# A change to a kernel

A Trainium2 kernel in raw Bass. Each change is traced through the code before it is run; then its result is given, and at the end why.

## The inputs

From the reference program:

~~~python
kernel_name = 'mk_sandwich_d1_jaxref_r8_7156fe'
_drawn_inputs = setup_inputs
def setup_inputs(seed: int=0):
    np.random.seed(seed)
    _w = jnp.asarray
    def _L0_attn_setup():
        import jax, jax.numpy as jnp
        import numpy as np
        N_EMBD = 128
        N_HEAD = 16
        HEAD_SIZE = 64
        LN_EPS = 0.001
        key = jax.random.key(seed)
        ks = jax.random.split(key, 7)
        B, S, D, H, E = (4, 256, N_EMBD, N_HEAD, HEAD_SIZE)
        x = jax.random.normal(ks[0], (B, S, D), dtype=jnp.float32)
        scale = 1.0 / np.sqrt(D)
        Wq = jax.random.normal(ks[1], (H, D, E), dtype=jnp.float32) * scale
        Wk = jax.random.normal(ks[2], (H, D, E), dtype=jnp.float32) * scale
        Wv = jax.random.normal(ks[3], (H, D, E), dtype=jnp.float32) * scale
        Wo = jax.random.normal(ks[4], (H * E, D), dtype=jnp.float32) * scale
        gamma = jnp.ones((D,), dtype=jnp.float32)
        beta = jnp.zeros((D,), dtype=jnp.float32)
        return {'x': x, 'Wq': Wq, 'Wk': Wk, 'Wv': Wv, 'Wo': Wo, 'gamma': gamma, 'beta': beta}
    _L0_attn_in = _L0_attn_setup()
    def _L0_ffn_setup():
        import jax, jax.numpy as jnp
        import numpy as np
        S, B, H, F, E, K = (256, 4, 128, 512, 8, 2)
        key = jax.random.key(seed)
        k1, k2, k3, k4 = jax.random.split(key, 4)
        scale_h = 1.0 / np.sqrt(H)
        scale_f = 1.0 / np.sqrt(F)
        return {'x': jax.random.normal(k1, (S, B, H), dtype=jnp.float32), 'router_w': jax.random.normal(k2, (H, E), dtype=jnp.float32) * scale_h, 'w1': jax.random.normal(k3, (E, H, F), dtype=jnp.float32) * scale_h, 'w2': jax.random.normal(k4, (E, F, H), dtype=jnp.float32) * scale_f}
    _L0_ffn_in = _L0_ffn_setup()
    _d = {'L0_attn_x': _L0_attn_in['x'], 'L0_attn_Wq': _L0_attn_in['Wq'], 'L0_attn_Wk': _L0_attn_in['Wk'], 'L0_attn_Wv': _L0_attn_in['Wv'], 'L0_attn_Wo': _L0_attn_in['Wo'], 'L0_attn_gamma': _L0_attn_in['gamma'], 'L0_attn_beta': _L0_attn_in['beta'], 'L0_ffn_router_w': _L0_ffn_in['router_w'], 'L0_ffn_w1': _L0_ffn_in['w1'], 'L0_ffn_w2': _L0_ffn_in['w2']}
    _x0 = _d['L0_attn_x']
    _d['L0_attn_x'] = jax.random.normal(jax.random.fold_in(jax.random.key(seed), 1), (16, 256, 128), dtype=_x0.dtype)
    del _x0
    return _d
def setup_inputs(seed=0):
    import zlib
    import numpy as np
    out = dict(_drawn_inputs(seed))
    spreads = {'L0_attn_gamma': (1.0, 0.2), 'L0_attn_beta': (0.0, 0.1)}
    factors = {}
    for name, (base, spread) in spreads.items():
        noise = np.random.default_rng([zlib.crc32(name.encode()), seed]).standard_normal(out[name].shape)
        drawn = base * np.exp(spread * noise) if base else spread * noise
        out[name] = jnp.asarray(drawn.astype(out[name].dtype))
    for name, factor in factors.items():
        out[name] = (out[name] * factor).astype(out[name].dtype)
    return out
~~~

## The kernel

This version passes the check below. Parts that the changes do not touch are left out, as marked.

~~~python
from contextlib import ExitStack
import concourse.bass as bass
from concourse import mybir
ALU = mybir.AluOpType
ACT = mybir.ActivationFunctionType
F32 = mybir.dt.float32
F32R = mybir.dt.float32r
BF16 = mybir.dt.bfloat16
U32 = mybir.dt.uint32
I32 = mybir.dt.int32
AX_X = mybir.AxisListType.X
P = 128
# ... lines 13 to 15 left out
def sandwich_kernel(nc, x, wq, wk, wv, wo, gamma, beta, router_w, w1, w2, out):
    B, S, D = x.shape
    H, _, E = wq.shape
    NE, _, F = w1.shape
    T = S // P
    NP = H // 2
    NF = F // P
    NT = B * T
    GT = 4
# ... lines 25 to 43 stand in the diff
        def sb(name, shape, dt=F32):
            return ctx.enter_context(nc.sbuf_tensor(name, shape, dt))
# ... lines 46 to 48 left out
        def sem(name):
            if name not in sems:
                sems[name] = ctx.enter_context(nc.semaphore(name))
            return sems[name]
        wqk_in = sb("wqk_in", [P, 2, H * E])
        wqk_hi = sb("wqk_hi", [P, 2, H * E], F32R)
        wqk_lo = sb("wqk_lo", [P, 2, H * E], F32R)
        wv_in = sb("wv_in", [P, H * E])
        wv_hi = sb("wv_hi", [P, H * E], F32R)
# ... lines 58 to 60 left out
        w1_hi = sb("w1_hi", [P, NE, F], F32R)
        w1_lo = sb("w1_lo", [P, NE, F], F32R)
# ... lines 63 to 66 left out
        ident = sb("ident", [P, P])
# ... lines 68 to 80 left out
        v_sb = sb("v_sb", [P, T, H * E])
# ... lines 82 to 112 left out
        before = sb("before", [P, 2 * T * NE])
# ... lines 114 to 118 left out
        ids = sb("ids", [P, K, T])
        base0 = sb("base0", [P, NE])
# ... lines 121 to 127 stand in the diff
        cnt_i = sb("cnt_i", [1, NE], I32)
        n_tiles = sb("n_tiles", [1, NE])
        ends = sb("ends", [1, NE])
        over = sb("over", [1, LATE, NE])
        over_n = sb("over_n", [1, LATE, NE])
        upto = sb("upto", [1, NE + 1])
        early = sb("early", [1, NE + 1])
        left = sb("left", [1, NE])
        skip = sb("skip", [1, NE])
        first_row = sb("first_row", [1, 1])
        tile_e = sb("tile_e", [1, LATE])
        tile_s = sb("tile_s", [1, LATE])
        tile_r = sb("tile_r", [1, LATE])
# ... lines 141 to 154 stand in the diff
        PT1, O = PT1O[:, 0:S], PT1O[:, S:2 * S]
        LATE_Q, EARLY_Q = slice(0, S), slice(S, S + P)
# ... lines 157 to 162 left out
        pt0_sb, pt1_sb = sem("pt0_sb"), sem("pt1_sb")
        pv_mm, o_sb = sem("pv_mm"), sem("o_sb")
        got_ld = [sem(f"got_ld{k}") for k in range(RING)]
        back_st = [sem(f"back_st{k}") for k in range(RING)]
# ... lines 167 to 170 left out
        wk_ld = [sem(f"wk_ld{g}") for g in range(2)]
        w1_in_f, w1_hi_f, w1_lo_f = (w[:].rearrange("p e f -> p (e f)") for w in (w1_in, w1_hi, w1_lo))
# ... lines 173 to 179 stand in the diff
        LAG = 2
        def over_batches(body):
# ... lines 182 to 187 left out
        def there(b, back=0):
# ... lines 189 to 201 left out
        def at(b, n, size):
            return slice(b * n, b * n + size) if isinstance(b, int) else bass.ds(b * n, size)
        @block.sync
        def _(sp):
            sp.dma_start(x_in[:], x_tiles[0]).then_inc(sem("x_in_ld"), 16)
            def load_qk(g):
                hs = slice(8 * g, 8 * g + 8)
                for i, (src, loaded) in enumerate(((wq, wq_ld[g]), (wk, wk_ld[g]))):
                    sp.dma_start(wqk_in[:, i, half_cols(g)].rearrange("p (h e) -> p h e", h=8),
                                 src[hs].rearrange("h d e -> d h e")).then_inc(loaded, 16)
# ... lines 212 to 215 left out
            sp.dma_start(wo_sb[:], wo.rearrange("(c p) d -> p c d", p=P)).then_inc(sem("wo_ld"), 16)
# ... lines 217 to 221 left out
            sp.dma_start(rw_sb[:], router_w).then_inc(sem("ffn_ld"), 16)
            def expert_weights(b):
                if b == 0:
                    sp.dma_start(w1_in[:], w1.rearrange("e d f -> d e f")).then_inc(sem("w1_ld"), 16)
                if b == 1:
                    for e in range(NE):
# ... lines 228 to 235 stand in the diff
                    sp.dma_start(x_in[:], x_tiles[b + 1]).then_inc(sem("x_in_ld"), 16)
                if there(b, 1):
                    if there(b, 2):
                        sp.wait_ge(sem("x1_done"), b - 1)
                    sp.dma_start(x_res[:], x_tiles[b - 1]).then_inc(sem("x_res_ld"), 16)
                if isinstance(b, int) and b < 2:
                    expert_weights(b)
            def table_values(row, largest, why):
# ... lines 244 to 277 stand in the diff
            for g in range(4):
                load_results(g)
            for g in range(NG + 2):
                if g + 4 < NG:
                    sp.wait_ge(sem("z_sum"), g + 1)
                    load_results(g + 4)
                if g >= 2:
                    sp.wait_ge(sem("y_out_done"), g - 1)
                    sp.dma_start(out_groups[g - 2], y_out[:, g % 2]).then_inc(out_st[g % 2], 16)
            for k in range(2):
                sp.wait_ge(out_st[k], 16 * (NG // 2))
        @block.tensor
        def _(pe):
            mm = nc.tensor.matmul
            def x_transpose(b):
                pe.wait_ge(sem("xn_done"), b + 1)
                for t in range(T):
                    last = nc.tensor.transpose(M[:, t * P:(t + 1) * P], xn[:, t, :], ident[:])
                last.then_inc(sem("xt_mm"), 1)
            pe.wait_ge(sem("ident_ok"), 1)
            x_transpose(0)
            def product3(dst, a_hi, a_lo, b_hi, b_lo, start=True):
                mm(dst, a_hi, b_hi, start=start, stop=False, skip_group_check=True)
                mm(dst, a_hi, b_lo, start=False, stop=False, skip_group_check=True)
                return mm(dst, a_lo, b_hi, start=False, stop=True, skip_group_check=True)
            def qk_proj(c):
                cs = slice(c * P, (c + 1) * P)
                for i in range(2):
                    last = product3(M[:, i * S:(i + 1) * S], wqk_hi[:, i, cs], wqk_lo[:, i, cs],
# ... lines 307 to 355 left out
            def batch(b):
                for j in range(NP):
# ... lines 358 to 430 left out
                    if there(b):
                        pe.wait_ge(nrm, 2 * p + 2)
                        if not (first and j == 0):
                            pe.wait_ge(pt0_sb, p)
# ... lines 435 to 441 left out
            def rows_before(r, dst, fresh):
                pe.wait_ge(sem("sel_ok"), r + 1)
                groups = [(0, [(earlier, 0)]), (1, [(earlier, 1), (ones_bf, 0)]), (2, [(ones_bf, 0), (ones_bf, 1)])]
                for g, terms in groups:
                    for n, (lhs, t) in enumerate(terms):
# ... lines 447 to 454 stand in the diff
                return list(nc.values_load_multi_w_load_instructions(
# ... lines 456 to 530 stand in the diff
                    pe.wait_ge(sem("zn_done"), g - 3)
                for r in range(K):
                    last = mm(sum_bank[g % 4][:], ident[:], zz[:, g % 4, r].rearrange("p t d -> p (t d)"),
                              start=(r == 0), stop=(r == K - 1))
                last.then_inc(sem("z_sum"), 1)
        @block.vector
        def _(dve):
            v = nc.vector
            def stats(kind, src, tiles, done):
                for t in range(tiles):
                    last = v.bn_stats(stat[kind][:, t, :], src[:, t, :])
                return last
            def moments(kind, tiles):
                for t in range(tiles):
                    last = v.bn_aggr(mv[kind][:, t, :], stat[kind][:, t, :])
                return last
            def normalise(kind, dst, src, tiles):
                for t in range(tiles):
                    last = v.tensor_scalar(dst[:, t, :], src[:, t, :], mv[kind][:, t, 0:1], rstd[kind][:, t:t + 1],
# ... lines 550 to 590 left out
            def batch(b):
                for j in range(NP):
# ... lines 593 to 643 left out
                    if is_last(b) and j == NP - 1:
                        begin_tiles()
# ... lines 646 to 652 stand in the diff
                if j == 0:
                    rows = x1[:, at(r, T, T), :]
# ... lines 655 to 657 left out
                    dve.drain()
                    moments("f", T).then_inc(sem("mv_f"), 1)
                if j == 1:
                    rows = x1[:, at(r, T, T), :]
# ... lines 662 to 732 left out
            def first_norm(b):
                dve.wait_ge(sem("rstd_a"), b + 1)
                normalise("a", z1, att, T).then_inc(sem("z1_done"), 1)
                if is_last(b):
                    dve.drain()
                    v.tensor_tensor(z2[:], z1[:], gamma_t[:], ALU.mult)
                    dve.drain()
                    v.tensor_tensor(z2[:], z2[:], beta_t[:], ALU.add).then_inc(sem("z2_done"), 1)
# ... lines 741 to 743 left out
            def finish(b):
                dve.wait_ge(sem("rstd_z"), b + 1)
                normalise("z", z3, z2, T).then_inc(sem("z3_done"), 1)
                if is_last(b):
                    dve.drain()
                    dve.wait_ge(sem("x_res_ld"), 16 * B)
                    v.tensor_tensor(x1[:, at(b, T, T), :], x_res[:], z3[:], ALU.add).then_inc(sem("x1_done"), 1)
            dve.wait_ge(sem("consts_ok"), 1)
            v.tensor_copy(base[:], base0[:])
            def count_tiles(round_up):
                v.tensor_tensor(cnt_f[:], base[0:1, :], base0[0:1, :], ALU.subtract)
# ... lines 755 to 761 stand in the diff
                v.tensor_tensor_scan(ends[:], ones_row[:], per_expert[:], 0.0, ALU.mult, ALU.add)
                dve.drain()
                v.tensor_tensor(over[:, 0:n], ends[:].unsqueeze(1).broadcast_to([1, n, NE]),
                                tile_no[:, 0:n].unsqueeze(2).broadcast_to([1, n, NE]), ALU.is_le)
            def skips(n):
                v.tensor_tensor(over_n[:, 0:n], over[:, 0:n], skip[:].unsqueeze(1).broadcast_to([1, n, NE]), ALU.mult)
# ... lines 768 to 774 stand in the diff
                if j == 0:
                    v.memset(expert_of[:], 0)
# ... lines 777 to 780 left out
                    to_float()
                if j == 2:
# ... lines 783 to 798 stand in the diff
                if step > 5:
                    return
# ... lines 801 to 807 stand in the diff
                    v.tensor_tensor(left[:], n_tiles[:], early[:, 0:NE], ALU.subtract)
                if step == 2:
                    spans(LATE, left)
                    v.tensor_tensor(skip[:], early[:, 1:NE + 1], early[:, 0:NE], ALU.subtract)
# ... lines 812 to 854 stand in the diff
                    dve.wait_ge(sem("z_sum"), g + 1)
                    for t in range(GT):
                        v.bn_stats(stat[o][:, t, :], sum_bank[g % 4][:, t * D:(t + 1) * D])
                    dve.drain()
# ... lines 859 to 877 left out
        def _(act):
# ... lines 879 to 914 left out
            def batch(b):
                for j in range(NP):
                    p = NP * b + j
                    first = isinstance(b, int) and b == 0
# ... lines 919 to 932 left out
                    if there(b, 2) and j == 2:
                        act.wait_ge(sem("xfT_mm"), b - 1)
                        a.activation(xfT[:], M[:, 0:S], ACT.Copy).then_inc(sem("xfT_sb"), 1)
                    if done:
                        o_copy(p - 1)
                    if there(b, 2):
# ... lines 939 to 941 left out
                        if j == (6 if there(b) else 5):
                            if there(b, 3):
                                act.wait_ge(sem("sent_st"), 16 * K * T * (b - 2))
                            for k in range(K):
                                q = a.activation(rec[k][:, :, 0:D], xf[:], ACT.Copy)
                            q.then_inc(sem("rec_ok"), 1)
# ... lines 948 to 989 stand in the diff
                if g >= 2:
                    act.wait_ge(sem("y_out_done"), g - 1)
                for t in range(GT):
# ... lines 993 to 996 left out
        def _(pool):
# ... lines 998 to 1004 left out
            q.affine_select(out=ident[:], in_=ident[:], compare_op=ALU.not_equal, fill=1.0, base=0,
                            pattern=[[-1, P]], channel_multiplier=1).then_inc(sem("ident_ok"), 1)
            pool.wait_ge(sem("ident_ok"), 1)
            q.tensor_copy(ident_bf[:], ident[:])
            q.affine_select(out=mask[:], in_=mask[:], compare_op=ALU.is_ge, fill=MASKED, base=0,
                            pattern=[[0, 2], [-1, P]], channel_multiplier=1).then_inc(sem("mask_ok"), 1)
            def inverse_root(kind, tiles, eps, n):
                pool.wait_ge(sem(f"mv_{kind}"), n)
                q.tensor_tensor(ve[kind][:, 0:tiles], mv[kind][:, 0:tiles, 1], eps[:, 0:tiles], ALU.add)\
                    .then_inc(sem(f"ve_{kind}"), 1)
                pool.wait_ge(sem(f"ve_{kind}"), n)
                q.tensor_tensor(rstd[kind][:, 0:tiles], ve[kind][:, 0:tiles], half[:, 0:tiles], ALU.pow)\
                    .then_inc(sem(f"rstd_{kind}"), 1)
# ... lines 1018 to 1029 left out
                   allow_small_or_imprecise_dtypes=True)
            q.iota(tile_no[:], pattern=[[1, TILES]], base=0, channel_multiplier=0,
                   allow_small_or_imprecise_dtypes=True).then_inc(sem("iota_ok"), 1)
# ... lines 1033 to 1039 stand in the diff
            q.tensor_copy(xn_res[:], xn[:]).then_inc(sem("xn_kept"), 1)
            def tail(b):
                if not is_last(b):
# ... lines 1043 to 1045 left out
                if not is_last(b):
                    pool.wait_ge(sem("z1_done"), b + 1)
                    q.tensor_tensor(z2[:], z1[:], gamma_t[:], ALU.mult).then_inc(sem("z_g"), 1)
                    pool.wait_ge(sem("z_g"), b + 1)
                    q.tensor_tensor(z2[:], z2[:], beta_t[:], ALU.add).then_inc(sem("z2_done"), 1)
            def tail_end(b):
                inverse_root("z", T, ln_eps, b + 1)
                if not is_last(b):
                    pool.wait_ge(sem("z3_done"), b + 1)
                    pool.wait_ge(sem("x_res_ld"), 16 * b + 16)
                    q.tensor_tensor(x1[:, at(b, T, T), :], x_res[:], z3[:], ALU.add).then_inc(sem("x1_done"), 1)
            def send(r, choices=range(K)):
# ... lines 1058 to 1060 left out
                for k in choices:
                    for t in range(T):
                        q.indirect_dma_start(sent, bass.IndirectOffsetOnAxis(ap=slot[:, k, t:t + 1], axis=0),
                                             rec[k][:, t, :], None).then_inc(sem("sent_st"), 16)
# ... lines 1065 to 1072 stand in the diff
            def split_w1(b, first):
                if not (isinstance(b, int) and 1 <= b <= W1_BATCHES):
# ... lines 1075 to 1077 left out
                for j in range(first, min(first + 3, NP)):
                    n = NP * (b - 1) + j
                    cs = slice(n * W1_SLICE, (n + 1) * W1_SLICE)
                    pool.wait_ge(qk_mm, NP * b + j + 2)
                    q.tensor_copy(w1_hi_f[:, cs], w1_in_f[:, cs]).then_inc(sem("w1_h"), 1)
                    pool.wait_ge(sem("w1_h"), n + 1)
                    q.tensor_tensor(w1_lo_f[:, cs], w1_in_f[:, cs], w1_hi_f[:, cs].bitcast(F32), ALU.subtract)\
                        .then_inc(sem("w1_ok"), 1)
            def batch(b):
                if there(b, 2) and there(b, 1):
                    inverse_root("f", T, ln_eps, b - 1)
                if there(b) and there(b, -1):
                    inverse_root("x", T, ln_eps, b + 2)
                if there(b) and there(b, 1):
# ... lines 1092 to 1094 left out
                    tail_end(b - 1)
                    split_w1(b, 6)
# ... lines 1097 to 1122 stand in the diff
                q.tensor_tensor(ve[o][:], mv[o][:, :, 1], ln_eps[:], ALU.add).then_inc(sem("ve_o"), 1)
                pool.wait_ge(sem("ve_o"), g + 1)
# ... lines 1125 to 1136 left out
        args.append(nc.dram_tensor(name, a.shape, mybir.dt.from_np(a.dtype), kind="ExternalInput").ap())
# ... lines 1138 to 1141 left out
~~~

## The check

Each version is built for the chip and then run in the instruction-level simulator with its race detector on. The run must end, and the outputs must be finite and agree with the reference within bounds. A version can fail by a data race, a semaphore race, a deadlock, NaN or inf, wrong values, a read of memory that it has not written, or a refusal by the build. The simulator fills memory that was never written with NaN and refuses most reads of bytes that still belong to an earlier tile.

## Change 1, to the kernel above

~~~diff
--- before.py
+++ after.py
@@ -25,19 +25,21 @@
     NG = NT // GT
     N = NT * P
     K = 2
-    CAP = N + P
-    TILES = K * NT + NE
-    RING = 8
-    EARLY = 3 * RING
+    ROWS = 2 * P
+    CAP = N + ROWS
+    TILES = K * N // ROWS + NE - 1
+    RING = 4
+    EARLY = 4 * RING
     LATE = TILES - EARLY
-    assert EARLY <= K * T * (B - 3) - NE
+    LOOP_END = TILES // RING * RING
+    assert EARLY * ROWS <= K * T * (B - 3) * P - NE * (ROWS - 1)
     REC = D + 4
     C_ID, C_GATE = D, D + 1
-    SPARE = NE + TILES - K * NT
-    assert (D, E, T, NP, F) == (P, P // 2, 2, 8, 512) and NT % GT == 0 and TILES % RING == 0
+    UNUSED = TILES - K * N // ROWS
+    assert (D, E, T, NP, F) == (P, P // 2, 2, 8, 512) and NT % GT == 0
     x_tiles = x.rearrange("b (t p) d -> b p t d", p=P)
     sent = nc.dram_tensor("sent_rows", ((NE + 1) * CAP, REC), F32, kind="Internal").ap()
-    back = nc.dram_tensor("expert_rows", (K * N + SPARE * P, D), F32, kind="Internal").ap()
+    back = nc.dram_tensor("expert_rows", (K * N + ROWS, D), F32, kind="Internal").ap()
     back_groups = back[0:K * N, :].rearrange("(r g k p) d -> r g p k d", r=K, k=GT, p=P)
     out_groups = out.rearrange("b (t p) d -> p (b t) d", p=P).rearrange("p (g k) d -> g p k d", k=GT)
     with ExitStack() as ctx:
@@ -121,7 +123,7 @@
         base = sb("base", [P, NE])
         earlier = sb("earlier", [P, P], BF16)
         ones_bf = sb("ones_bf", [P, P], BF16)
-        pad_rec = sb("pad_rec", [P, SPARE, REC])
+        pad_rec = sb("pad_rec", [P, 2, REC])
         tile_no = sb("tile_no", [1, TILES])
         ones_row = sb("ones_row", [1, NE])
         cnt_f = sb("cnt_f", [1, NE])
@@ -141,14 +143,13 @@
         expert_of = sb("expert_of", [1, TILES + RING], I32)
         row_of = sb("row_of", [1, TILES], I32)
         pad_row = sb("pad_row", [1, NE], I32)
-        got = sb("got", [P, RING, REC])
-        gT_hi = sb("gT_hi", [P, 2, P], F32R)
-        gT_lo = sb("gT_lo", [P, 2, P], F32R)
-        hid = sb("hid", [P, 2, F])
-        hidT = sb("hidT", [P, 2, F])
-        yo = v_sb[:].rearrange("p t c -> p (t c)")[:, 0:RING * D].rearrange("p (k d) -> p k d", k=RING)
+        got = sb("got", [P, RING, 2, REC])
+        gT = wv_hi[:].rearrange("p (s i r) -> p s i r", s=2, i=2)
+        w1_e = wqk_hi[:].rearrange("p i c -> p (i c)").rearrange("p (s i f) -> p s i f", s=2, i=2)
+        hidT = sb("hidT", [P, 2, NF, ROWS])
+        yo = v_sb[:].rearrange("p t c -> p (t c)")[:, 0:RING * ROWS].rearrange("p (k t d) -> p k t d", k=RING, t=2)
         zz = w1_in[:].rearrange("p e f -> p (e f)").rearrange("p (s r k d) -> p s r k d", s=4, r=K, k=GT)
-        zn = hid[:].rearrange("p s (k d) -> p s k d", k=GT)
+        zn = hidT[:, 0].rearrange("p c r -> p (c r)").rearrange("p (s k d) -> p s k d", s=2, k=GT)
         y_out = sb("y_out", [P, 2, GT, D])
         SC = [ctx.enter_context(nc.psum_tensor(f"SC{n}", [P, 2, 512], F32)) for n in range(2)]
         PT0, PT1O, M, A = (bank(n) for n in ("PT0", "PT1O", "M", "A"))
@@ -173,7 +174,7 @@
         W1_BATCHES = 2
         W1_SLICE = NE * F // (NP * W1_BATCHES)
         block = ctx.enter_context(nc.Block())
-        up_bank, out_bank, rows_bank = (SC[0][:, 0], SC[0][:, 1]), (SC[1][:, 1], A), SC[1][:, 0]
+        out_bank, rows_bank = A[:, 0:2 * D], PT0[:, 0:ROWS]
         sum_bank = (SC[0][:, 0], SC[0][:, 1], SC[1][:, 0], SC[1][:, 1])
         def before_out(attending):
             return (A[:, T * D:] if attending else O)[:, 0:(T + 1) * NE]
@@ -228,8 +229,9 @@
                         sp.dma_start(w2_sb[:, e], w2[e].rearrange("(c p) d -> p c d", p=P))\
                             .then_inc(sem("ffn_ld"), 16)
                     sp.wait_ge(sem("pad_ok"), 1)
-                    sp.dma_start(sent[NE * CAP:NE * CAP + (SPARE - NE) * P, :].rearrange("(k p) c -> p k c", p=P),
-                                 pad_rec[:, NE:, :]).then_inc(sem("spare_st"), 16)
+                    for k in range(UNUSED):
+                        rows = sent[NE * CAP + k * ROWS:NE * CAP + (k + 1) * ROWS, :]
+                        sp.dma_start(rows.rearrange("(t p) c -> p t c", p=P), pad_rec[:]).then_inc(sem("spare_st"), 16)
             def batch(b):
                 if there(b, -1) and there(b):
                     sp.wait_ge(sem("xn_done"), b + 1)
@@ -244,34 +246,37 @@
                 return nc.values_load_multi_w_load_instructions(
                     row, engines=[mybir.EngineType.SP], min_val=0, max_val=largest,
                     skip_runtime_bounds_check_because=why)[1]
-            def load_tiles(it, first):
-                rows = table_values(row_of[0:1, at(it, RING, RING)], NE * CAP + (SPARE - NE) * P,
-                                    "a tile's rows are in its expert's region or the spare tiles after the last")
-                for k in range(RING):
-                    if not first:
-                        sp.wait_ge(back_st[k], 16 * it)
-                    sp.dma_start(got[:, k, :], sent[bass.ds(rows[k], P), :]).then_inc(got_ld[k], 16)
+            def load_tiles(it, n=RING):
+                rows = table_values(row_of[0:1, at(it, RING, n)], NE * CAP + (UNUSED - 1) * ROWS,
+                                    "a tile's rows are in its expert's region or the unused tiles' after the last")
+                for k in range(n):
+                    if not (isinstance(it, int) and it == 0):
+                        sp.wait_ge(back_st[k], 32 * it)
+                    sp.dma_start(got[:, k], sent[bass.ds(rows[k], ROWS), :].rearrange("(t p) c -> p t c", p=P))\
+                        .then_inc(got_ld[k], 16)
             def batch_and_early(b):
                 if isinstance(b, int) and b == B:
                     sp.wait_ge(sem("early_ok"), 1)
                     sp.wait_ge(sem("sent_st"), 16 * K * T * (B - 3))
-                    load_tiles(0, True)
+                    load_tiles(0)
                 batch(b)
             over_batches(batch_and_early)(sp)
-            load_tiles(1, False)
-            load_tiles(2, False)
+            for it in range(1, EARLY // RING):
+                load_tiles(it)
             sp.wait_ge(sem("pads_known"), 1)
-            rows = table_values(pad_row[0:1, :], NE * CAP - P, "an expert gets N rows at most, its region has CAP")
+            rows = table_values(pad_row[0:1, :], NE * CAP - ROWS, "an expert gets N rows at most, its region has CAP")
             for e in range(NE // 2):
-                sp.dma_start(sent[bass.ds(rows[e], P), :], pad_rec[:, e, :]).then_inc(sem("pad_st"), 16)
+                sp.dma_start(sent[bass.ds(rows[e], ROWS), :].rearrange("(t p) c -> p t c", p=P), pad_rec[:])\
+                    .then_inc(sem("pad_st"), 16)
             sp.wait_ge(sem("sent_st"), 16 * K * NT)
             sp.wait_ge(sem("pad_st"), 16 * NE)
-            sp.wait_ge(sem("spare_st"), 16)
+            sp.wait_ge(sem("spare_st"), 16 * UNUSED)
             sp.wait_ge(sem("table_ok"), 1)
             with sp.Fori(EARLY // RING, TILES // RING) as it:
-                load_tiles(it, False)
+                load_tiles(it)
+            load_tiles(TILES // RING, TILES - LOOP_END)
             for k in range(RING):
-                sp.wait_ge(back_st[k], 16 * (TILES // RING))
+                sp.wait_ge(back_st[k], 32 * (TILES // RING + (k < TILES - LOOP_END)))
             def load_results(g):
                 for r in range(K):
                     sp.dma_start(zz[:, g % 4, r], back_groups[r, g]).then_inc(zz_ld[g % 4], 16)
@@ -447,8 +452,6 @@
                         last = mm(dst[:, g * NE:(g + 1) * NE], lhs[:], sel_bf[:, t, :],
                                   start=(fresh and g == 0), stop=(n == len(terms) - 1), skip_group_check=True)
                 last.then_inc(sem("before_mm"), 1)
-            w1h = w1_hi[:].rearrange("p e f -> p (e f)")
-            w1l = w1_lo[:].rearrange("p e f -> p (e f)")
             w2f = w2_sb[:].rearrange("p e c d -> p (e c d)")
             assert F == NF * D
             def experts(first, n):
@@ -456,75 +459,75 @@
                     expert_of[0:1, at(first, 1, n)], engines=[mybir.EngineType.PE], min_val=0,
                     max_val=(NE - 1) * F,
                     skip_runtime_bounds_check_because="the table's entries are clamped to the last expert")[1])
-            def rows_T(n, k, it, first):
+            def rows_T(n, k, it, dst):
                 pe.wait_ge(got_ld[k], 16 * (it + 1))
-                if not first:
+                if not (isinstance(n, int) and n < 2):
                     pe.wait_ge(sem("g_split"), n)
-                nc.tensor.transpose(rows_bank[:, 0:P], got[:, k, 0:D], ident[:]).then_inc(sem("gT_mm"), 1)
-            def up(n, k, e, first):
+                for t in range(2):
+                    last = nc.tensor.transpose(dst[:, t * P:(t + 1) * P], got[:, k, t, 0:D], ident[:])
+                last.then_inc(sem("gT_mm"), 1)
+            def up(n, s):
+                pe.wait_ge(sem("w1_e"), n + 1)
                 pe.wait_ge(sem("g_split"), n + 1)
-                if not first:
-                    pe.wait_ge(sem("gelu"), n - 1)
-                c = bass.ds(e, F)
-                product3(up_bank[k % 2][:, :], gT_hi[:, k % 2, :], gT_lo[:, k % 2, :], w1h[:, c], w1l[:, c])\
-                    .then_inc(sem("up_mm"), 1)
-            def hidden_T(n, k, first):
-                pe.wait_ge(sem("gelu"), n + 1)
-                if not first:
-                    pe.wait_ge(sem("hidT_sb"), n)
+                if not (isinstance(n, int) and n < 2):
+                    pe.wait_ge(sem("gelu"), 2 * n - 2)
                 for c in range(NF):
-                    last = nc.tensor.transpose(PT0[:, c * P:(c + 1) * P], hid[:, k % 2, c * P:(c + 1) * P], ident[:])
-                last.then_inc(sem("hidT_mm"), 1)
-            def down(n, k, e, first):
-                pe.wait_ge(sem("hidT_sb"), n + 1)
-                if first:
+                    fs = slice(c * P, (c + 1) * P)
+                    last = product3(SC[s][:, c // 2, c % 2 * ROWS:(c % 2 + 1) * ROWS],
+                                    w1_e[:, s, 0, fs], w1_e[:, s, 1, fs], gT[:, s, 0, :], gT[:, s, 1, :],
+                                    start=(c % 2 == 0))
+                    if c % 2 == 1:
+                        last.then_inc(sem("up_mm"), 1)
+            def down(n, s, e):
+                pe.wait_ge(sem("gelu"), 2 * n + 2)
+                if isinstance(n, int) and n == 0:
                     pe.wait_ge(sem("att_done"), B)
                 else:
-                    pe.wait_ge(sem("yo_done"), n - 1)
+                    pe.wait_ge(sem("yo_done"), n)
                 w2_e = w2f[:, bass.ds(e, F)]
-                for c in range(NF):
-                    last = mm(out_bank[k % 2][:, 0:D], hidT[:, k % 2, c * P:(c + 1) * P],
-                              w2_e[:, c * D:(c + 1) * D], start=(c == 0), stop=(c == NF - 1))
+                for t in range(2):
+                    for c in range(NF):
+                        last = mm(out_bank[:, t * D:(t + 1) * D], hidT[:, s, c, t * P:(t + 1) * P],
+                                  w2_e[:, c * D:(c + 1) * D], start=(t == 0 and c == 0), stop=(c == NF - 1),
+                                  skip_group_check=True)
                 last.then_inc(sem("out_mm"), 1)
-            def tile_step(it, k, e):
+            def ahead_step(it, k):
                 n = it * RING + k
-                first, last = isinstance(n, int) and n == 0, isinstance(n, int) and n == TILES - 1
-                hidden_T(n, k, first)
-                if not last:
-                    up(n + 1, (k + 1) % RING, e[k + 2], first)
+                if not (isinstance(n, int) and n + 1 >= TILES):
+                    up(n + 1, (k + 1) % 2)
+                if isinstance(n, int) and n == 0:
+                    pe.wait_ge(pt0_sb, NP * B)
                 if not (isinstance(n, int) and n + 2 >= TILES):
-                    rows_T(n + 2, (k + 2) % RING, it + (k + 2) // RING, False)
-                if not first:
-                    down(n - 1, (k - 1) % RING, e[k], isinstance(n, int) and n <= 2)
-                if last:
-                    down(n, k, e[k + 1], False)
-            def ring(it):
-                e = experts(it * RING, RING + 2)
-                for k in range(RING):
-                    tile_step(it, k, e)
+                    rows_T(n + 2, (k + 2) % RING, it + (k + 2) // RING, rows_bank)
+            def ring(it, n=RING):
+                e = experts(it * RING, n)
+                for k in range(n):
+                    ahead_step(it, k)
+                    down(it * RING + k, k % 2, e[k])
             offsets = []
             def begin_tiles():
                 pe.wait_ge(sem("w1_ok"), NP * W1_BATCHES)
                 pe.wait_ge(sem("ffn_ld"), 16 * (NE + 1))
                 pe.wait_ge(sem("early_ok"), 1)
                 pe.wait_ge(exp_done[1], NP * B)
-                rows_T(0, 0, 0, True)
-                rows_T(1, 1, 0, False)
-                up(0, 0, experts(0, 2)[1], True)
+                rows_T(0, 0, 0, SC[1][:, 0, 0:ROWS])
+                rows_T(1, 1, 0, SC[1][:, 1, 0:ROWS])
+                up(0, 0)
             def epilogue_tile(b, j):
+                n = (b - B) * RING + j // 2
                 if j == 0:
-                    offsets[:] = experts((b - B) * RING, RING + 2)
-                tile_step(b - B, j, offsets)
+                    offsets[:] = experts((b - B) * RING, RING)
+                if j % 2 == 0:
+                    ahead_step(b - B, j // 2)
+                else:
+                    down(n, j // 2 % 2, offsets[j // 2])
             over_batches(batch)(pe)
-            e = experts(EARLY - RING, RING + 1)
-            for k in range(RING):
-                if k == RING - 1:
-                    pe.wait_ge(sem("table_ok"), 1)
-                    e += experts(EARLY + 1, 1)
-                tile_step(EARLY // RING - 1, k, e)
-            with pe.Fori(EARLY // RING, TILES // RING - 1) as it:
+            for it in range(2, EARLY // RING):
                 ring(it)
-            ring(TILES // RING - 1)
+            pe.wait_ge(sem("table_ok"), 1)
+            with pe.Fori(EARLY // RING, TILES // RING) as it:
+                ring(it)
+            ring(TILES // RING, TILES - LOOP_END)
             for g in range(NG):
                 pe.wait_ge(zz_ld[g % 4], 16 * K * (g // 4 + 1))
                 if g >= 4:
@@ -646,7 +649,10 @@
                     if not there(b):
                         if b == B + 1 and j == NP - 1:
                             late_table(0)
-                        tile_step((b - B) * RING + j, j)
+                        if j == 0:
+                            w1_at[:] = experts((b - B) * RING + 2, RING)
+                        if j % 2 == 0:
+                            tile_step((b - B) * RING + j // 2, j // 2, w1_at[j // 2])
             def over_e(a):
                 return a.unsqueeze(2).broadcast_to([P, T, NE])
             def router(r, j):
@@ -755,7 +761,7 @@
                 dve.drain()
                 v.tensor_scalar(cnt_i[:], cnt_f[:], float(round_up), None, ALU.add)
             def to_float():
-                v.tensor_scalar(cnt_i[:], cnt_i[:], P.bit_length() - 1, None, ALU.logical_shift_right)
+                v.tensor_scalar(cnt_i[:], cnt_i[:], ROWS.bit_length() - 1, None, ALU.logical_shift_right)
                 dve.drain()
                 v.tensor_copy(n_tiles[:], cnt_i[:])
             def spans(n, per_expert):
@@ -768,7 +774,7 @@
                 v.tensor_reduce(tile_e[:, 0:n], over[:, 0:n], AX_X, ALU.add)
             def offsets(first, n):
                 v.tensor_reduce(tile_s[:, 0:n], over_n[:, 0:n], AX_X, ALU.add)
-                v.tensor_scalar(expert_of[:, first + 1:first + 1 + n], tile_e[:, 0:n], float(NE - 1), float(F),
+                v.tensor_scalar(expert_of[:, first:first + n], tile_e[:, 0:n], float(NE - 1), float(F),
                                 ALU.min, ALU.mult)
             def early_table(j):
                 dve.drain()
@@ -783,16 +789,16 @@
                     spans(EARLY, n_tiles)
                 if j == 3:
                     v.tensor_scalar(upto[:, 1:NE + 1], ends[:], float(EARLY), None, ALU.min)
-                    v.tensor_scalar(skip[:], n_tiles[:], -float(P), float(CAP), ALU.mult, ALU.add)
+                    v.tensor_scalar(skip[:], n_tiles[:], -float(ROWS), float(CAP), ALU.mult, ALU.add)
                     dve.drain()
                     v.tensor_tensor(early[:, 0:NE], upto[:, 1:NE + 1], upto[:, 0:NE], ALU.subtract)
                     skips(EARLY)
                 if j == 4:
                     offsets(0, EARLY)
                 if j == 5:
-                    v.scalar_tensor_tensor(tile_r[:, 0:EARLY], tile_no[:, 0:EARLY], float(P), tile_s[:, 0:EARLY],
+                    v.scalar_tensor_tensor(tile_r[:, 0:EARLY], tile_no[:, 0:EARLY], float(ROWS), tile_s[:, 0:EARLY],
                                            ALU.mult, ALU.add)
-                    v.tensor_scalar(first_row[:], early[:, 0:1], float(P), None, ALU.mult)
+                    v.tensor_scalar(first_row[:], early[:, 0:1], float(ROWS), None, ALU.mult)
                     dve.drain()
                     v.tensor_copy(row_of[:, 0:EARLY], tile_r[:, 0:EARLY]).then_inc(sem("early_ok"), 1)
             def late_table(step):
@@ -801,7 +807,7 @@
                 dve.drain()
                 if step == 0:
                     v.tensor_copy(pad_row[:], base[0:1, :]).then_inc(sem("pads_known"), 1)
-                    count_tiles(P - 1)
+                    count_tiles(ROWS - 1)
                 if step == 1:
                     to_float()
                     dve.drain()
@@ -812,43 +818,57 @@
                 if step == 3:
                     v.tensor_tensor(skip[:], skip[:], left[:], ALU.subtract)
                     dve.drain()
-                    v.tensor_scalar(skip[:], skip[:], float(P), float(CAP), ALU.mult, ALU.add)
+                    v.tensor_scalar(skip[:], skip[:], float(ROWS), float(CAP), ALU.mult, ALU.add)
                     dve.drain()
                     skips(LATE)
                 if step == 4:
                     offsets(EARLY, LATE)
                 if step == 5:
-                    v.scalar_tensor_tensor(tile_r[:], tile_no[:, 0:LATE], float(P), tile_s[:], ALU.mult, ALU.add)
+                    v.scalar_tensor_tensor(tile_r[:], tile_no[:, 0:LATE], float(ROWS), tile_s[:], ALU.mult, ALU.add)
                     dve.drain()
                     v.tensor_scalar(row_of[:, EARLY:TILES], tile_r[:], first_row[:], None, ALU.add)\
                         .then_inc(sem("table_ok"), 1)
-            def split_rows(n, k):
+            def experts(first, n):
+                return list(nc.values_load_multi_w_load_instructions(
+                    expert_of[0:1, at(first, 1, n)], engines=[mybir.EngineType.DVE], min_val=0,
+                    max_val=(NE - 1) * F,
+                    skip_runtime_bounds_check_because="the table's entries are clamped to the last expert")[1])
+            w1_at = []
+            def expert_weights(s, e):
+                v.tensor_copy(w1_e[:, s, 0, :], w1_hi_f[:, bass.ds(e, F)])
+                v.tensor_copy(w1_e[:, s, 1, :], w1_lo_f[:, bass.ds(e, F)]).then_inc(sem("w1_e"), 1)
+            def split_rows(n, s, src):
                 dve.wait_ge(sem("gT_mm"), n + 1)
-                v.tensor_copy(gT_hi[:, k % 2, :], rows_bank[:, 0:P]).then_inc(sem("g_h"), 1)
+                v.tensor_copy(gT[:, s, 0, :], src).then_inc(sem("g_h"), 1)
                 dve.wait_ge(sem("g_h"), n + 1)
-                v.tensor_tensor(gT_lo[:, k % 2, :], rows_bank[:, 0:P], gT_hi[:, k % 2, :].bitcast(F32),
-                                ALU.subtract).then_inc(sem("g_split"), 1)
+                v.tensor_tensor(gT[:, s, 1, :], src, gT[:, s, 0, :].bitcast(F32), ALU.subtract)\
+                    .then_inc(sem("g_split"), 1)
             def begin_tiles():
-                split_rows(0, 0)
-                split_rows(1, 1)
-            def tile_step(n, k):
-                dve.wait_ge(sem("hidT_mm"), n + 1)
-                if not (isinstance(n, int) and n < 2):
-                    dve.wait_ge(sem("out_mm"), n - 1)
-                v.tensor_copy(hidT[:, k % 2, :], PT0[:]).then_inc(sem("hidT_sb"), 1)
-                if not (isinstance(n, int) and n + 2 >= TILES):
-                    if isinstance(n, int) and n == 0:
-                        dve.wait_ge(sem("up_mm"), 1)
-                    split_rows(n + 2, k)
+                e = experts(0, 2)
+                for n in range(2):
+                    expert_weights(n, e[n])
+                    split_rows(n, n, SC[1][:, n, 0:ROWS])
+            def tile_step(n, k, e):
+                dve.wait_ge(sem("up_mm"), 2 * n + 2)
+                expert_weights(k % 2, e)
+                split_rows(n + 2, k % 2, rows_bank)
             over_batches(batch)(dve)
-            for k in range(RING):
-                tile_step(EARLY - RING + k, k)
-                late_table(k + 1)
-            with dve.Fori(EARLY // RING, TILES // RING - 1) as it:
+            for first in range(2 * RING, EARLY, RING):
+                if first + RING == EARLY:
+                    for step in range(4, 6):
+                        late_table(step)
+                    dve.drain()
+                e = experts(first + 2, RING)
                 for k in range(RING):
-                    tile_step(it * RING + k, k)
-            for k in range(RING):
-                tile_step(TILES - RING + k, k)
+                    tile_step(first + k, k, e[k])
+                    if first == 2 * RING and k < 3:
+                        late_table(k + 1)
+            with dve.Fori(EARLY // RING, TILES // RING) as it:
+                e = experts(it * RING + 2, RING)
+                for k in range(RING):
+                    tile_step(it * RING + k, k, e[k])
+            e = experts(LOOP_END + 2, 1)
+            tile_step(LOOP_END, 0, e[0])
             for g in range(NG + 2):
                 if g < NG:
                     o = f"o{g % 2}"
@@ -948,42 +968,49 @@
                     if there(b) and (j < NP - 2 or there(b, -1)):
                         qk_copy(p + 2)
                     if is_last(b) and j == NP - 1:
-                        gelu(0, 0, True)
+                        gelu(0, 0)
                     if not there(b):
-                        tile_step(b - B, j)
-            def gelu(n, k, first):
-                act.wait_ge(sem("up_mm"), n + 1)
-                if not first:
-                    act.wait_ge(sem("hidT_mm"), n - 1)
-                a.activation(hid[:, k % 2, :], up_bank[k % 2][:], ACT.Gelu_apprx_tanh).then_inc(sem("gelu"), 1)
+                        n = (b - B) * RING + j // 2
+                        if j % 2 == 0:
+                            gelu(n + 1, (j // 2 + 1) % 2)
+                        else:
+                            gated(n, j // 2, b - B)
+            def gelu(n, s):
+                for u in range(2):
+                    act.wait_ge(sem("up_mm"), 2 * n + u + 1)
+                    if not (isinstance(n, int) and n < 2):
+                        act.wait_ge(sem("out_mm"), n - 1)
+                    a.activation(hidT[:, s, 2 * u:2 * u + 2, :].rearrange("p c r -> p (c r)"), SC[s][:, u, :],
+                                 ACT.Gelu_apprx_tanh).then_inc(sem("gelu"), 1)
             def gated(n, k, it):
                 act.wait_ge(sem("out_mm"), n + 1)
                 if not (isinstance(it, int) and it == 0):
-                    act.wait_ge(back_st[k], 16 * it)
-                a.activation(yo[:, k, :], out_bank[k % 2][:, 0:D], ACT.Copy, scale=got[:, k, C_GATE:C_GATE + 1])\
-                    .then_inc(sem("yo_done"), 1)
+                    act.wait_ge(back_st[k], 32 * it)
+                for t in range(2):
+                    last = a.activation(yo[:, k, t, :], out_bank[:, t * D:(t + 1) * D], ACT.Copy,
+                                        scale=got[:, k, t, C_GATE:C_GATE + 1])
+                last.then_inc(sem("yo_done"), 1)
             def tile_step(it, k):
                 n = it * RING + k
-                if not (isinstance(n, int) and n == TILES - 1):
-                    gelu(n + 1, (k + 1) % RING, isinstance(n, int) and n == 0)
-                if not (isinstance(n, int) and n == 0):
-                    gated(n - 1, (k - 1) % RING, it if k else it - 1)
-                if isinstance(n, int) and n == TILES - 1:
-                    gated(n, k, it)
+                if not (isinstance(n, int) and n + 1 >= TILES):
+                    gelu(n + 1, (k + 1) % 2)
+                gated(n, k, it)
             over_batches(batch)(act)
             act.wait_ge(sem("pads_known"), 1)
             rows = nc.values_load_multi_w_load_instructions(
-                pad_row[0:1, :], engines=[mybir.EngineType.Activation], min_val=0, max_val=NE * CAP - P,
+                pad_row[0:1, :], engines=[mybir.EngineType.Activation], min_val=0, max_val=NE * CAP - ROWS,
                 skip_runtime_bounds_check_because="an expert gets N rows at most, its region has CAP")[1]
             for e in range(NE // 2, NE):
-                nc.scalar.dma_start(sent[bass.ds(rows[e], P), :], pad_rec[:, e, :]).then_inc(sem("pad_st"), 16)
-            for k in range(RING):
-                tile_step(EARLY // RING - 1, k)
-            with act.Fori(EARLY // RING, TILES // RING - 1) as it:
+                nc.scalar.dma_start(sent[bass.ds(rows[e], ROWS), :].rearrange("(t p) c -> p t c", p=P), pad_rec[:])\
+                    .then_inc(sem("pad_st"), 16)
+            for it in range(2, EARLY // RING):
                 for k in range(RING):
                     tile_step(it, k)
-            for k in range(RING):
-                tile_step(TILES // RING - 1, k)
+            with act.Fori(EARLY // RING, TILES // RING) as it:
+                for k in range(RING):
+                    tile_step(it, k)
+            for k in range(TILES - LOOP_END):
+                tile_step(TILES // RING, k)
             for g in range(NG):
                 h = g % 2
                 act.wait_ge(sem("shift_ok"), g + 1)
@@ -1033,7 +1060,7 @@
             pool.wait_ge(sem("iota_ok"), 1)
             q.affine_select(out=earlier[:], in_=earlier[:], compare_op=ALU.is_gt, fill=0.0, base=0,
                             pattern=[[1, P]], channel_multiplier=-1).then_inc(sem("consts_ok"), 1)
-            q.iota(pad_rec[:, :, C_ID].bitcast(I32), pattern=[[P, SPARE]], base=K * N, channel_multiplier=1)\
+            q.iota(pad_rec[:, :, C_ID].bitcast(I32), pattern=[[P, 2]], base=K * N, channel_multiplier=1)\
                 .then_inc(sem("pad_ok"), 1)
             pool.wait_ge(sem("gb_ld"), 16 * 2 * T)
             pool.wait_ge(sem("xn_done"), 1)
@@ -1065,8 +1092,10 @@
             def store(n, k):
                 pool.wait_ge(sem("yo_done"), n + 1)
                 q.sem_inc(sem("store_turn"), 1)
-                q.indirect_dma_start(back, bass.IndirectOffsetOnAxis(ap=got[:, k, C_ID:C_ID + 1].bitcast(I32), axis=0),
-                                     yo[:, k, :], None).then_inc(back_st[k], 16)
+                for t in range(2):
+                    q.indirect_dma_start(
+                        back, bass.IndirectOffsetOnAxis(ap=got[:, k, t, C_ID:C_ID + 1].bitcast(I32), axis=0),
+                        yo[:, k, t, :], None).then_inc(back_st[k], 16)
             def stores(first, n):
                 for m in range(first, n):
                     store(m, m % RING)
@@ -1097,26 +1126,26 @@
                 if isinstance(b, int) and b == B:
                     send(B - 3, [0])
                     tail(B - 1)
-                    stores(0, 1)
                     send(B - 3, [1])
                     tail_end(B - 1)
-                    stores(1, 4)
+                    stores(0, 2)
                     inverse_root("f", T, ln_eps, B)
-                    stores(4, 7)
+                    stores(2, 3)
                 elif isinstance(b, int) and b == B + 1:
-                    stores(7, 8)
+                    stores(3, 4)
                     send(B - 2, [0])
-                    stores(8, 10)
+                    stores(4, 5)
                     send(B - 2, [1])
-                    stores(10, 14)
+                    stores(5, 7)
                     send(B - 1)
                 elif there(b, 2) and not is_last(b):
                     send(b - 2)
             over_batches(batch)(pool)
-            stores(14, 2 * RING)
-            with pool.Fori(2, TILES // RING) as it:
+            stores(7, EARLY)
+            with pool.Fori(EARLY // RING, TILES // RING) as it:
                 for k in range(RING):
                     store(it * RING + k, k)
+            stores(LOOP_END, TILES)
             for g in range(NG):
                 o = f"o{g % 2}"
                 pool.wait_ge(sem("mv_o"), g + 1)
~~~

### Trace

**Step 1, the hunks in order.**
- Constants: with B=16, NE=8, N=4096, the new values are ROWS=256, CAP=4352, TILES=39, RING=4, EARLY=16, LATE=23, LOOP_END=36, UNUSED=7. `back` shrinks to 8192+256 rows.
- Buffers: `pad_rec` has two blocks. `got` gains a half index. `gT` lies in `wv_hi`, `w1_e` in `wqk_hi`. `hid` is gone and `zn` lies in `hidT[:, 0]`.
- PSUM: `out_bank` is A[:, 0:256], `rows_bank` is PT0[:, 0:256], and up uses both banks of SC[s].
- SP: loads of 256 rows, `back_st` counted by 32, seven spare stores.
- PE: no hidden transpose; `ahead_step`, `down`, and a three-tile remainder.
- DVE: table indices lose their +1; it now loads expert offsets and copies weights into `w1_e`.
- ACT: `gelu` writes `hidT` in two halves; `gated` writes two halves.
- Pool: two scatters per tile and a new order of stores.

**Step 2, sizes.** The assert needs 16·256=4096 ≤ 6656−2040=4616, which holds. `w1_e` needs 2·2·512=2048 columns and `wqk_hi` has 2·1024. `gT` needs 2·2·256=1024 and `wv_hi` has 1024. `yo` needs 4·256=1024 columns, as before. `zn` needs 2·4·128=1024 and one `hidT` slot has 4·256. Tiles used are at least 32 and at most 39, so at most seven are unused, and they fit the extra region of `sent`.

**Step 3, are the table indices consistent?** `expert_of[:, first:first + n]` now puts tile n at entry n. PE reads `experts(it * RING, n)`: entries 0..3, 4..7, and so on, finally 36..38. DVE reads two ahead: `begin_tiles` 0..1, the epilogue 2..5 and 6..9, then 10..13. Before first=12 it runs late steps 4 and 5 and a drain, then reads 14..17, whose last two come from the late table. The loop reads 18..37, and `experts(LOOP_END + 2, 1)` reads 38. Late writes to 16..38 do not touch entries read earlier. PE waits `table_ok` before 16. The indices agree.

**Step 4, up through SC.** For tile n, s = n%2, since RING is even. `start=(c % 2 == 0)` clears the bank's bits; chunk c odd starts without it and finds clear bits, so it overwrites, as the Trainium skill's written-bit rule on the PSUM page gives. `up_mm` rises by 2 per tile. `gelu(n)` half u waits 2n+u+1 and reads bank u; while half 0 reads bank 0, PE may write bank 1, and these are separate banks. Reuse: `up(n)` waits `gelu` ≥ 2n−2, exactly both halves of tile n−2. Columns 0:256 and 256:512 match `hidT[:, s, 2u:2u+2]`.

**Step 5, first trips.** `rows_T(0)` and `rows_T(1)` go to the two banks of SC[1] after `exp_done[1]` reaches NP·B. `up(0)` writes SC[0]. `up(1)` writes SC[1] only after `g_split` ≥ 2, so DVE has read both transposes. `rows_T(2)` writes PT0 after `pt0_sb` ≥ NP·B and `g_split` ≥ 2.

**Step 6, weight and row slots.** DVE `tile_step(n)` waits `up_mm` ≥ 2n+2, then overwrites slot s for tile n+2; PE completes matmuls in order, so tile n's reads are over. PE waits `w1_e` ≥ n+1 and `g_split` ≥ n+1. The first `expert_weights` has no wait of its own, neither for `w1_ok` nor for projection reads of `wqk_hi`. Pool finishes those splits in batches 1 and 2, and DVE has since waited on Pool's `rstd` signals, which follow in Pool order. The last projection is consumed by `qk_copy(p + 2)` at j=5, while this copy stands at j=7; DVE's waits there are among lines left out.

**Step 7, down and its bank.** One start at t=0, c=0 clears bank A; t=1 finds clear bits in its own columns. `down(n)` waits `yo_done` ≥ n, so ACT has read tile n−1. `down(0)` waits `att_done` ≥ B. `gelu(n)` waits `out_mm` ≥ n−1 before overwriting `hidT` slot s. In the epilogue `before_out(False)` uses O, so A is not shared with it.

**Step 8, ring and remainder.** Each store adds 32 to `back_st[k]`. `load_tiles(it)` and `gated` wait 32·it, the full total of all earlier stores into that slot, and no later store can begin first. The loop covers it=4..8. At n=35, `rows_T(37)` uses slot 1 and waits 160, met by `load_tiles(9, 3)`. At n=36 PE issues `up(37)` and `rows_T(38)`; n=37 issues `up(38)`; n=38 only `down`. ACT and DVE give the same last counts: 39 splits, 78 gelus. Pool stores 0..6, 7..15, 16..35, 36..38. SP's final waits are 320 for slots 0..2 and 288 for slot 3.

**Step 9, can the shorter ring lock the epilogue?** `rows_T(n+2)` needs tile n−2 stored. `rows_T(4)`, in PE's j=4 of batch B, needs store 0, which Pool now issues after `tail_end(B - 1)`. That waits for `mv_z`. DVE's `tile_step(2)` at j=4 waits for `rows_T(4)`. So a cycle exists only if DVE's z moments stand after that point. Their place is left out. `rows_T(6)` needs store 2, after `inverse_root("f", T, ln_eps, B)`; the router's j=0 work precedes the tile at the end of that turn if it is placed as in an ordinary batch. This stays open.

**Step 10, shared spare rows.** All padding now carries ids 8192..8447. Neighbouring partial or unused tiles scatter to the same rows of `back`. Tiles four or more apart are ordered through `back_st` and `gated`; neighbouring ones are not. The Trainium skill says two DMAs of one queue are not ordered in completion. This is an unordered write pair, though both write only rows that `back_groups`, which takes 0:K·N, never reads. Whether the detector follows the runtime rows of a scatter is not shown: the old stores to `back` were also unordered between slots, but with distinct rows. Within one scatter the ids stay distinct.

**Step 11, end phase.** `zn` overwrites `hidT[:, 0]` last read by `down(38)`; ACT has waited `out_mm` ≥ 39 in `gated(38)` by then. `zz` loads follow the final `back_st` waits.

**Step 12, weighing.** Values, slots, banks and counts close on the printed lines. Two risks remain: the unordered writes to discarded spare rows, and the moved first store behind `tail_end`. Values cannot suffer from the first. The riskiest new access is the copy into `w1_e` over `wqk_hi`, closed in its steady state by `dve.wait_ge(sem("up_mm"), 2 * n + 2)`. A pass is the likelier forecast, with a data race over the spare rows as the main alternative.

Verdict before the run: it passes the check (chance of passing: 60 in 100).

### Result

The version failed with a data race.

~~~text
RaceCondition: Single-core race (core 0)
WRITE(expert_rows) without proper synchronization with prior op WRITE(expert_rows) that updates back_st1 to 144, but this WRITE only waited on back_st1 >= 128. Both are SDMA packets (numbered per (queue, engine) ring, over the whole run, in the order their producers registered them): prior is packet #98 on SWDGE queue 0 (qPoolDynamic) engine 15; current is packet #101 on SWDGE queue 0 (qPoolDynamic) engine 8: different SDMA engines of one queue, and nothing but a waited semaphore orders packets across engines. Remedy: wait the earlier DMA's semaphore before issuing the later one, or keep every [cut]
Prior Instruction I-13907 :  PL DMACopy out=[dt.float32@expert_rows_set:[[128, 8448], [1, 128]]] in=[dt.float32@v_sb_set+256:[[2048, 128], [1, 128]], dt.int32@got_set+392:[[1056, 128], [1, 1]], R[Pool_last_index_13905]] queue=qPoolDynamic mode=Copy oob_is_err=True cce_op=AluOpType.bypass single_packet=False ant_dge_precooked=False  update:S[back_st1]+=16
Current Instruction I-13920 :  PL DMACopy out=[dt.float32@expert_rows_set:[[128, 8448], [1, 128]]] in=[dt.float32@v_sb_set+640:[[2048, 128], [1, 128]], dt.int32@got_set+788:[[1056, 128], [1, 1]], R[Pool_last_index_13918]] queue=qPoolDynamic mode=Copy oob_is_err=True cce_op=AluOpType.bypass single_packet=False ant_dge_precooked=False  update:S[back_st2]+=16
~~~

## Trying a fix

Step 10 found it. The prior write is tile 17's first half (`got_set+392`, `back_st1` to 144), the current one tile 18's second half (`got_set+788`, `back_st2`). Both carry shared padding ids. The fix: give any four consecutive tiles disjoint padding ids.

~~~diff
--- before.py
+++ after.py
@@ -40,5 +40,6 @@
     x_tiles = x.rearrange("b (t p) d -> b p t d", p=P)
     sent = nc.dram_tensor("sent_rows", ((NE + 1) * CAP, REC), F32, kind="Internal").ap()
-    back = nc.dram_tensor("expert_rows", (K * N + ROWS, D), F32, kind="Internal").ap()
+    SPARE = NE + RING
+    back = nc.dram_tensor("expert_rows", (K * N + SPARE * ROWS, D), F32, kind="Internal").ap()
     back_groups = back[0:K * N, :].rearrange("(r g k p) d -> r g p k d", r=K, k=GT, p=P)
     out_groups = out.rearrange("b (t p) d -> p (b t) d", p=P).rearrange("p (g k) d -> g p k d", k=GT)
@@ -124,5 +125,5 @@
         earlier = sb("earlier", [P, P], BF16)
         ones_bf = sb("ones_bf", [P, P], BF16)
-        pad_rec = sb("pad_rec", [P, 2, REC])
+        pad_rec = sb("pad_rec", [P, 2 * SPARE, REC])
         tile_no = sb("tile_no", [1, TILES])
         ones_row = sb("ones_row", [1, NE])
@@ -232,5 +233,7 @@
                     for k in range(UNUSED):
                         rows = sent[NE * CAP + k * ROWS:NE * CAP + (k + 1) * ROWS, :]
-                        sp.dma_start(rows.rearrange("(t p) c -> p t c", p=P), pad_rec[:]).then_inc(sem("spare_st"), 16)
+                        h = 2 * (NE + k % RING)
+                        sp.dma_start(rows.rearrange("(t p) c -> p t c", p=P), pad_rec[:, h:h + 2, :])\
+                            .then_inc(sem("spare_st"), 16)
             def batch(b):
                 if there(b, -1) and there(b):
@@ -267,5 +270,6 @@
             rows = table_values(pad_row[0:1, :], NE * CAP - ROWS, "an expert gets N rows at most, its region has CAP")
             for e in range(NE // 2):
-                sp.dma_start(sent[bass.ds(rows[e], ROWS), :].rearrange("(t p) c -> p t c", p=P), pad_rec[:])\
+                sp.dma_start(sent[bass.ds(rows[e], ROWS), :].rearrange("(t p) c -> p t c", p=P),
+                             pad_rec[:, 2 * e:2 * e + 2, :])\
                     .then_inc(sem("pad_st"), 16)
             sp.wait_ge(sem("sent_st"), 16 * K * NT)
@@ -1002,5 +1006,6 @@
                 skip_runtime_bounds_check_because="an expert gets N rows at most, its region has CAP")[1]
             for e in range(NE // 2, NE):
-                nc.scalar.dma_start(sent[bass.ds(rows[e], ROWS), :].rearrange("(t p) c -> p t c", p=P), pad_rec[:])\
+                nc.scalar.dma_start(sent[bass.ds(rows[e], ROWS), :].rearrange("(t p) c -> p t c", p=P),
+                                    pad_rec[:, 2 * e:2 * e + 2, :])\
                     .then_inc(sem("pad_st"), 16)
             for it in range(2, EARLY // RING):
@@ -1061,5 +1066,5 @@
             q.affine_select(out=earlier[:], in_=earlier[:], compare_op=ALU.is_gt, fill=0.0, base=0,
                             pattern=[[1, P]], channel_multiplier=-1).then_inc(sem("consts_ok"), 1)
-            q.iota(pad_rec[:, :, C_ID].bitcast(I32), pattern=[[P, 2]], base=K * N, channel_multiplier=1)\
+            q.iota(pad_rec[:, :, C_ID].bitcast(I32), pattern=[[P, 2 * SPARE]], base=K * N, channel_multiplier=1)\
                 .then_inc(sem("pad_ok"), 1)
             pool.wait_ge(sem("gb_ld"), 16 * 2 * T)
~~~

Each expert gets 256 padding ids of its own, and unused tiles cycle through four further sets. A set recurs four tiles later, where `gated` has waited for the older store's full `back_st`. `pad_rec` grows to 12,672 bytes per partition; with the printed buffers that shrank, the total stays about 96 bytes below the passing kernel's. Space, a left-out fill of `pad_rec` and a later hidden fault remain as risks, but a pass is likely. Chance of passing: 82 in 100.

The patched version passed the check.

The run confirms that with disjoint padding ids the kernel passes, its buffers fit, and no further fault shows in the check; it was not run on a chip. The patch cures the fault for the check and adds no ordering between scatters. It gives up the small `pad_rec` and `back`. Waiting in `store` for the previous tile's full `back_st` would also mend it, by ordering every pair of neighbouring tiles' scatters (not run). The experts' and unused tiles' hunks were not tested separately.

## Why change 1 failed

The deciding rule, in the message and on the Trainium skill's DMA page, is that only a waited semaphore orders packets across SDMA engines.

Before the change, `pattern=[[P, SPARE]]` with `pad_rec[:, e, :]` and `pad_rec[:, NE:, :]` gave every block its own ids, so unordered scatters had disjoint rows.

A chip's output would not suffer by the code: `back_groups` reads only `back[0:K * N, :]`, so the contested rows are discarded (not run).

On a chip. Only the checker objects to this; by the code and the pages no harm to the result on a chip follows (not run).

The trace in hindsight. Step 10 found the fault but left it open: "Whether the detector follows the runtime rows of a scatter is not shown". Its own next remark settled this. The kernel before the change also left neighbouring slots' scatters unordered, each with the whole of `back` as target, and passed. A check that ignored rows would have refused it, so the check must follow rows.

Step 12 then leaned on "Values cannot suffer", which answers the value comparison but not the race check, and ranked a pass first.

Step 9's possible deadlock did not occur. The message comes at tile 18's store, past the epilogue, and the patched version keeps that store order and passes. The ring, bank and semaphore counts of steps 4, 5, 7 and 8 hold.

To carry over. When a change merges scratch rows that several indirect stores in flight may target, check that unordered stores still have disjoint rows, even if nobody reads them. If the passing kernel left such stores unordered, distinct rows may be what kept it free of a race.
